# A change to a kernel

A Trainium2 kernel in raw Bass for eight cores. Each change is traced through the code before it is run; then its result is given, and at the end why.

## The inputs

From the reference program:

~~~python
kernel_name = 'mk_seq_preln_d1_jaxref_2048_f1e665'
def setup_inputs(seed: int = 0):
    np.random.seed(seed)
    _w = jnp.asarray
    def _L0_attn_setup():
        import math
        import jax, jax.numpy as jnp
        import numpy as np
        B, S, D, H, DH = (2, 2048, 2048, 16, 128)
        def _alibi_slopes(n):
            def pow2(m):
                start = 2 ** (-2 ** (-(math.log2(m) - 3)))
                return [start * start ** i for i in range(m)]
            if math.log2(n).is_integer():
                return pow2(n)
            c = 2 ** math.floor(math.log2(n))
            return pow2(c) + _alibi_slopes(2 * c)[0::2][:n - c]
        def _alibi_mask(n_heads, q_len, kv_len):
            slopes = jnp.asarray(np.array(_alibi_slopes(n_heads), dtype=np.float32))
            bias = slopes[:, None, None] * jnp.arange(kv_len, dtype=jnp.float32)[None, None, :]
            i = jnp.arange(q_len)[:, None]
            j = jnp.arange(kv_len)[None, :]
            causal = jnp.where(j > i, -jnp.inf, 0.0).astype(jnp.float32)
            return causal[None, :, :] + bias
        key = jax.random.key(seed)
        k1, k2, k3, k4, k5 = jax.random.split(key, 5)
        scale = 1.0 / math.sqrt(D)
        return {'resid_pre': jax.random.normal(k1, (B, S, D), dtype=jnp.float32), 'Wq': jax.random.normal(k2, (H * DH, D), dtype=jnp.float32) * scale, 'Wk': jax.random.normal(k3, (H * DH, D), dtype=jnp.float32) * scale, 'Wv': jax.random.normal(k4, (H * DH, D), dtype=jnp.float32) * scale, 'Wo': jax.random.normal(k5, (D, H * DH), dtype=jnp.float32) * scale}
    _L0_attn_in = _L0_attn_setup()
    def _L0_ffn_setup():
        import jax, jax.numpy as jnp
        import numpy as np
        ZERO_POINT = 128.0
        def _dequant(wq, scale):
            return (wq.astype(jnp.float32) - ZERO_POINT) * scale[:, None]
        key = jax.random.key(seed)
        ks = jax.random.split(key, 7)
        H, I = (2048, 8192)
        B, S = (2, 2048)
        hidden_state = jax.random.normal(ks[0], (B, S, H), dtype=jnp.float32)
        gate_w = jax.random.randint(ks[1], (I, H), 0, 256, dtype=jnp.int32)
        up_w = jax.random.randint(ks[2], (I, H), 0, 256, dtype=jnp.int32)
        down_w = jax.random.randint(ks[3], (H, I), 0, 256, dtype=jnp.int32)
        gate_scale = jax.random.uniform(ks[4], (I,), dtype=jnp.float32) * 0.02
        up_scale = jax.random.uniform(ks[5], (I,), dtype=jnp.float32) * 0.02
        down_scale = jax.random.uniform(ks[6], (H,), dtype=jnp.float32) * 0.02
        return {'hidden_state': hidden_state, 'gate_w': gate_w, 'gate_scale': gate_scale, 'up_w': up_w, 'up_scale': up_scale, 'down_w': down_w, 'down_scale': down_scale}
    _L0_ffn_in = _L0_ffn_setup()
    _d = {
        "L0_attn_resid_pre": _L0_attn_in["resid_pre"],
        "L0_attn_Wq": _L0_attn_in["Wq"],
        "L0_attn_Wk": _L0_attn_in["Wk"],
        "L0_attn_Wv": _L0_attn_in["Wv"],
        "L0_attn_Wo": _L0_attn_in["Wo"],
        "L0_ffn_gate_w": _L0_ffn_in["gate_w"],
        "L0_ffn_gate_scale": _L0_ffn_in["gate_scale"],
        "L0_ffn_up_w": _L0_ffn_in["up_w"],
        "L0_ffn_up_scale": _L0_ffn_in["up_scale"],
        "L0_ffn_down_w": _L0_ffn_in["down_w"],
        "L0_ffn_down_scale": _L0_ffn_in["down_scale"],
    }
    _x0 = _d["L0_attn_resid_pre"]
    _d["L0_attn_resid_pre"] = jax.random.normal(jax.random.fold_in(jax.random.key(seed), 1), (16, 2048, 2048), dtype=_x0.dtype)
    del _x0
    return _d
~~~

## The kernel

This version passes the check below. Parts that the changes do not touch are left out, as marked.

~~~python
import math
from contextlib import ExitStack
import numpy as np
import ml_dtypes
import concourse.bass as bass
import concourse.mybir as mybir
from concourse.bass_utils import run_bass_kernel_spmd
F32 = mybir.dt.float32
BF16 = mybir.dt.bfloat16
I32 = mybir.dt.int32
AX = mybir.AxisListType.X
ALU = mybir.AluOpType
AF = mybir.ActivationFunctionType
B, S, D, H, DH = 16, 2048, 2048, 16, 128
NC = 8
I = 8192
BL = B // NC
T = BL * S
DC = D // 128
ICN = I // 128
TT = T // 128
TB = T // 512
NQ = S // 128
NG = NQ // 4
TBS = S // 512
DB = D // 512
EPS = 1e-5
ISQ = 1.0 / math.sqrt(DH)
NEG = -1.0e30
CLIP = 1024.0
NHD = BL * H
NR = NHD * NQ
NU = 3 * TBS
QN = NU * 4
LNROW = NQ // 8
MAX_LAG = 1
EXP_LAG = 2
SCALE_LAG = 3
TURN_LAG = 4
V_LAG = 4
AV_LAG = 8
END_LAG = AV_LAG + 1
CH = tuple((qt + 4) // 4 for qt in range(NQ))
CH_UP = tuple(sum(CH[:qt]) for qt in range(NQ + 1))
GR = tuple((qt + 8) // 8 for qt in range(NQ))
GR_UP = tuple(sum(GR[:qt]) for qt in range(NQ + 1))
def chunks(row):
    return (row // NQ) * CH_UP[NQ] + CH_UP[row % NQ]
def groups(row):
    return (row // NQ) * GR_UP[NQ] + GR_UP[row % NQ]
def _room(qt):
    def width(lag):
        return ((qt - lag) % NQ + 1) * 128
    act = (CH[qt] * 0.18 + width(0) * 0.00083 + 0.48 + width(EXP_LAG) * 0.00084
           + GR[(qt - TURN_LAG) % NQ] * 0.17 + width(TURN_LAG) * 0.00083 + 0.3)
    dve = (CH[qt] * 0.15 + 0.1 + width(0) * 0.00106
           + 0.14 + width(MAX_LAG) * 0.00105
           + 0.35 + width(SCALE_LAG) * 0.00027 + 0.2)
    pe = 0.1 + width(0) * 0.00043 + width(TURN_LAG) * 0.00065
    if (qt - AV_LAG) % 4 == 0:
        pe += 0.21 * (((qt - AV_LAG) % NQ) + 4)
    return max(0.2, 1.1 * max(act, dve) - pe)
def _fill_table(first):
    room = [_room(qt) for qt in range(NQ)]
    total = sum(room[first:])
    table, done = [], 0.0
    for qt in range(NQ):
        steps = []
        for c in range(CH[qt]):
            if qt >= first:
                done += room[qt] / CH[qt]
            steps.append(min(QN, round(QN * done / total)))
        table.append(steps)
    table[NQ - 1][-1] = QN
    return table
FILL = _fill_table(0)
FILL_LATE = _fill_table(NQ // 2 - 2)
def filled(nh, qt, c):
    if nh == NHD - 1:
        return 0
    if qt < 0:
        return 0
    return (FILL_LATE if nh % H == H - 1 else FILL)[qt][c]
def units_in(row):
    if row < 0 or row >= NR:
        return range(0)
    nh, qt = row // NQ, row % NQ
    return range(filled(nh, qt - 1, -1) // 4, filled(nh, qt, -1) // 4)
def v_units_in(row):
    return [u for u in units_in(row) if u < TBS]
def left(n):
    nh, u = n // NU, n % NU
    if nh == 0:
        return 2 * TBS, TBS
    if u < TBS:
        return 0, nh * TBS + u + 1
    return nh * 2 * TBS + u - TBS + 1, 0
def av_group(row):
    g = row - AV_LAG
    return g // 4 if g >= 0 and g % 4 == 0 and g // 4 < NHD * NG else None
NWB = 6
PRO_EV = 2 * NQ + TBS
def pro_tile(tt, half):
    return 2 * tt + half + max(0, tt // 4 - 1)
def pro_v(tb):
    return 2 * min(4 * tb + 8, NQ) + tb
def turns(step):
    row = step - TURN_LAG
    out = [("p", g) for g in range(GR[row % NQ])] if 0 <= row < NR else []
    out += [("v", tb) for tb in v_units_in(step - V_LAG)]
    if BL > 1 and step < H * NQ:
        out += [("n", half) for half in range(2)
                if step % NQ == LNROW + 3 + half]
    return out
def in_first(turn):
    return turn == ("p", 0) or turn[0] == "n"
STEPS = NR + END_LAG
TURNS = [turns(step) for step in range(STEPS)]
TURN_UP = [PRO_EV + sum(len(t) for t in TURNS[:step]) for step in range(STEPS + 1)]
FIRST_UP = [PRO_EV + sum(in_first(k) for t in TURNS[:step] for k in t)
            for step in range(STEPS + 1)]
SECOND_UP = [sum(not in_first(k) for t in TURNS[:step] for k in t)
             for step in range(STEPS + 1)]
V_TURN = {(0, tb): pro_v(tb) + 1 for tb in range(TBS)}
N_TURN, N_FIRST = {}, {}
for _step in range(STEPS):
    for _k, (_kind, _n) in enumerate(TURNS[_step]):
        if _kind == "v":
            V_TURN[((_step - V_LAG) // NQ + 1, _n)] = TURN_UP[_step] + _k + 1
        if _kind == "n":
            N_TURN[_step // NQ] = TURN_UP[_step] + _k + 1
            N_FIRST[_step // NQ] = FIRST_UP[_step + 1]
def _alibi_slopes(n):
    def pow2(m):
        start = 2 ** (-(2 ** (-(math.log2(m) - 3))))
        return [start * start ** i for i in range(m)]
    if math.log2(n).is_integer():
        return pow2(n)
    c = 2 ** math.floor(math.log2(n))
    return pow2(c) + _alibi_slopes(2 * c)[0::2][: n - c]
def build_program():
    nc = bass.Bass("TRN2", target_bir_lowering=False)
    def dram(name, shape, dt, kind):
        return nc.dram_tensor(name, shape, dt, kind=kind).ap()
# ... lines 145 to 165 left out
    HW = D // 2
    JOBS = 6 * ICN
    JOBS_HEAD = -(-JOBS // NHD)
    def cast_job(ji):
        if ji < 4 * ICN:
            src, dst = ((wgi, wgbf), (wui, wubf))[(ji // 2) % 2]
            return src[ji // 4], dst[ji // 4], (ji % 2) * HW
        k = ji - 4 * ICN
        return wdi[k // 2], wdbf[k // 2], (k % 2) * HW
    with ExitStack() as ctx:
        def sem(name):
            return ctx.enter_context(nc.semaphore(name))
        def sems(name, n):
            return [sem(f"{name}{i}") for i in range(n)]
# ... lines 180 to 203 left out
        s_exp = sem("s_exp")
        s_rec = sem("s_rec")
        s_psc = sem("s_psc")
        s_tp = sem("s_tp")
        s_tpev = sem("s_tpev")
# ... lines 209 to 238 left out
        def sb(name, shape, dt, stack=ctx):
            return stack.enter_context(nc.sbuf_tensor(name, shape, dt))
# ... lines 241 to 254 left out
        with ExitStack() as pa:
# ... lines 256 to 260 left out
            SX = [sb(f"SX{i}", [128, max(S, D)], F32, pa) for i in range(3)]
            PP = [sb(f"PP{i}", [128, max(S, D)], BF16, pa) for i in range(3)]
            PT = sb("PT", [128, NQ, 512], BF16, pa)
# ... lines 264 to 269 left out
            pr_ps = [pa.enter_context(nc.psum_tensor(f"prps{i}", [128, 512], F32))
                     for i in range(2)]
            sc_ps = [pa.enter_context(nc.psum_tensor(f"scps{i}", [128, 512], F32))
                     for i in range(3)]
            tp_ps = [pa.enter_context(nc.psum_tensor(f"tpps{i}", [128, 8, 128], BF16))
                     for i in range(2)]
            z_ps = pa.enter_context(nc.psum_tensor("zps", [128, 512], F32))
        with ExitStack() as pbc:
# ... lines 278 to 280 left out
            with ExitStack() as pb:
# ... lines 282 to 286 left out
                o_ps = [pb.enter_context(nc.psum_tensor(f"ops{i}", [128, 512], F32))
                        for i in range(6)]
                tp2_ps = [pb.enter_context(
                    nc.psum_tensor(f"tp2ps{i}", [128, 8, 128], BF16))
                    for i in range(2)]
            with ExitStack() as pc:
# ... lines 293 to 297 left out
                ps8 = [pc.enter_context(nc.psum_tensor(f"ps8_{i}", [128, 512], F32))
                       for i in range(8)]
        def sv(j, n=1):
            return st[:, j:j + n]
        XB = SX + [xt]
        HC = DC // 2
        HS = S // 2
        LNS = 40
        def wait_attention(e):
            e.wait_ge(s_z, NHD * NG)
            e.wait_ge(s_zev, NHD * NG)
            e.wait_ge(s_tpev, FIRST_UP[STEPS])
            e.wait_ge(s_tpev1, SECOND_UP[STEPS])
            e.wait_ge(s_psc, NR)
            e.wait_ge(s_cast, JOBS)
            for i in range(2):
                e.wait_ge(s_zst[i], NHD * NG // 2 * 16)
                e.wait_ge(s_castst[i], JOBS // 2 * 16)
        def wait_norm2(e):
            e.wait_ge(s_o, TT * DB)
            e.wait_ge(s_norm2, TT)
            e.wait_ge(s_tpev2, 2 * TT)
            for i in range(3):
                e.wait_ge(s_x1st[i], len(range(i, TT, 3)) * 16)
            for i in range(2):
                e.wait_ge(s_xnst[i], TT // 2 * 16)
        with nc.Block() as block:
            @block.sync
            def _(e):
                def x_load(tt):
                    if tt >= 4:
                        e.wait_ge(s_norm, tt - 3)
                    e.dma_start(out=XB[tt % 4][:, :D],
                                in_=x[tt * 128:(tt + 1) * 128, :]
                                ).then_inc(s_xld[tt % 4], 16)
# ... lines 333 to 338 left out
                def blo_load(nh):
                    if nh >= 2:
                        e.wait_ge(s_x, chunks((nh - 1) * NQ))
                    e.dma_start(out=blo[nh % 2][:], in_=biasbi[nh % H][:, :HS]
                                ).then_inc(s_bias[nh % 2], 16)
                def bhi_load(nh):
                    if nh >= 1:
                        e.wait_ge(s_x, chunks(nh * NQ))
                    e.dma_start(out=bhi[:], in_=biasbi[nh % H][:, HS:]
                                ).then_inc(s_bhi, 16)
                def diag_load(nh, i):
                    if nh >= 1:
                        e.wait_ge(s_x, chunks((nh - 1) * NQ + (i + 1) * NQ // 2))
                    e.dma_start(out=diag[i][:],
                                in_=diagi[nh % H][:, i * HS:(i + 1) * HS]
                                ).then_inc(s_diag[i], 16)
                def z_load(zb):
                    if zb >= 2:
                        e.wait_ge(s_o, (zb - 1) * 4 * DB)
                    e.dma_start(out=z_sb[zb % 2][:],
                                in_=zs[:, :, zb * 512:(zb + 1) * 512]
                                .rearrange("h p t -> p h t")
                                ).then_inc(s_zld[zb % 2], 16)
                def xr_load(tt):
                    if tt >= 2:
                        e.wait_ge(s_oev, (tt - 1) * DB)
                    e.dma_start(out=xr[tt % 2][:],
                                in_=x[tt * 128:(tt + 1) * 128, :]
                                ).then_inc(s_xr[tt % 2], 16)
# ... lines 368 to 371 left out
                for row in range(STEPS + 1):
                    nh, qt = row // NQ, row % NQ
                    if row < NR and qt == 0:
                        if nh + 1 < NHD:
                            blo_load(nh + 1)
                        if nh >= 1:
                            bhi_load(nh)
                            diag_load(nh, 1)
                    if row < NR and qt == NQ // 2 and nh + 1 < NHD:
                        diag_load(nh + 1, 0)
                    if BL > 1 and nh < H and qt == 0:
                        tt = NQ + nh
                        e.wait_ge(s_norm, tt)
                        e.dma_start(out=xt[:], in_=x[tt * 128:(tt + 1) * 128, :]
                                    ).then_inc(s_xlds, 16)
                    if BL > 1 and nh < H and qt == LNROW + 5:
                        e.wait_ge(s_tpev, N_FIRST[nh])
                        e.dma_start(
                            out=xn1t[nh // 4][:, :, (nh % 4) * 128:
                                              (nh % 4 + 1) * 128],
                            in_=nst[:]).then_inc(s_nst, 16)
                    if BL > 1 and row == (H - 1) * NQ:
                        e.wait_ge(s_nst, (H - 1) * 16)
                        e.wait_ge(s_proj, H * NU)
                        for tb in range(TBS - 1):
                            e.dma_start(out=xnT[:, :, tb * 512:(tb + 1) * 512],
                                        in_=xn1t[tb]).then_inc(s_xn1[tb], 16)
                    if BL > 1 and row == (H - 1) * NQ + LNROW + 6:
                        e.wait_ge(s_nst, H * 16)
                        e.dma_start(out=xnT[:, :, (TBS - 1) * 512:S],
                                    in_=xn1t[TBS - 1]
                                    ).then_inc(s_xn1[TBS - 1], 16)
                    if row == min(H + 1, NHD - 1) * NQ:
                        if BL > 1:
                            e.wait_ge(s_nst, H * 16)
# ... lines 407 to 409 left out
                    g = av_group(row - 1)
                    if g is not None:
                        s, h, gq = g // (H * NG), (g // NG) % H, g % NG
                        e.wait_ge(s_zev, g + 1)
# ... lines 414 to 420 left out
                for tt in range(TT + 2):
                    if tt < TT:
# ... lines 423 to 426 left out
                        if tt + 2 < TT:
                            xr_load(tt + 2)
                        if tt % 4 == 3 and tt // 4 + 2 < TB:
                            z_load(tt // 4 + 2)
                    if tt >= 2:
# ... lines 432 to 444 left out
                def xn_load(tb):
                    if tb >= 2:
                        e.wait_ge(s_umm, (tb - 1) * ICN)
                    e.dma_start(out=xn2_sb[tb % 2][:], in_=xn2t[tb]
                                ).then_inc(s_xn[tb % 2], 16)
                def x1_load(n):
                    tb, dq, tc = n // (4 * DB), (n // 4) % DB, n % 4
                    if n >= 4:
                        e.wait_ge(s_res, n - 3)
                    e.dma_start(out=x1t[n % 4][:],
                                in_=x1s[(tb * 4 + tc) * 128:
                                        (tb * 4 + tc + 1) * 128,
                                        dq * 512:(dq + 1) * 512]
                                ).then_inc(s_x1r[n % 4], 16)
# ... lines 459 to 477 left out
            def _(e):
                def unit_bank(nh, n):
                    if nh == 0:
                        return (pr_ps + sc_ps)[n % 5]
                    return pr_ps[n % 2]
                def project(nh, u, lo, hi):
# ... lines 484 to 489 left out
                    if lo == 0:
                        e.wait_ge(s_w[w % 3], (w // 3 + 1) * 16)
                        if nh == 0:
                            if j < 2 and tb >= 2:
                                e.wait_ge(s_qkev, 2 * (tb - 2) + j + 1)
                            if j == 2 and tb >= 1:
                                e.wait_ge(s_vtev, tb)
                        if nh >= 1:
# ... lines 498 to 500 left out
                            if qk:
                                e.wait_ge(s_qkev, qk)
                        if nh >= H and nh % H == 0:
                            e.wait_ge(s_xn1[tb], 16)
                    for dc in range(lo, hi):
# ... lines 506 to 511 left out
                def fill(nh, q0, q1):
                    for q in range(q0, q1):
                        project(nh, q // 4, (q % 4) * DC // 4,
                                (q % 4 + 1) * DC // 4)
                def norm_transpose(bank, src, half):
                    for k in range(HC):
                        dc = half * HC + k
                        tp = e.transpose(out=bank[:, k, :],
                                         in_=src[:, dc * 128:(dc + 1) * 128],
                                         identity=id_bf[:])
                    tp.then_inc(s_tp, 1)
                def v_transpose(bank, nh, tb):
                    e.wait_ge(s_vtev, nh * TBS + tb + 1)
                    for k in range(4):
                        tp = e.transpose(
                            out=bank[:, k, :],
                            in_=vT[(nh * TBS + tb) % 4][:, k * 128:(k + 1) * 128],
                            identity=id_bf[:])
                    tp.then_inc(s_tp, 1)
                def p_transpose(row, g):
                    if g == 0:
                        e.wait_ge(s_tpev, FIRST_UP[row + TURN_LAG])
                    else:
                        e.wait_ge(s_tpev1, SECOND_UP[row + TURN_LAG])
                    e.wait_ge(s_psc, row + 1)
                    for k in range(min(8, row % NQ + 1 - g * 8)):
                        kc = g * 8 + k
                        tp = e.transpose(
                            out=tp_ps[g][:, k, :],
                            in_=PP[row % 3][:, kc * 128:(kc + 1) * 128],
                            identity=id_bf[:])
                    tp.then_inc(s_tp, 1)
                def other_transposes(step):
                    groups_now = sum(kind == "p" for kind, _ in TURNS[step])
                    first = FIRST_UP[step] + (groups_now >= 1)
                    second = SECOND_UP[step] + (groups_now == 2)
                    for kind, k in TURNS[step]:
                        if kind == "v":
                            e.wait_ge(s_tpev1, second)
                            v_transpose(tp_ps[1], (step - V_LAG) // NQ + 1, k)
                            second += 1
                        elif kind == "n":
                            e.wait_ge(s_tpev, first)
                            e.wait_ge(s_norm, NQ + step // NQ + 1)
                            norm_transpose(tp_ps[0], xnb, k)
                            first += 1
                def scores(row, c):
                    nh, qt = row // NQ, row % NQ
                    n = chunks(row) + c
                    w = min(512, (qt + 1) * 128 - c * 512)
                    if n >= 3:
                        e.wait_ge(s_x, n - 2)
                    e.matmul(out=sc_ps[n % 3][:, :w],
                             lhsT=qT[nh % 2][:, qt * 128:(qt + 1) * 128],
                             rhs=kT[nh % 2][:, c * 512:c * 512 + w],
                             start=True, stop=True).then_inc(s_sc, 1)
# ... lines 568 to 583 left out
                def pro_fill(tb, q0, q1):
                    e.wait_ge(s_tpev, pro_tile(4 * tb + 3, 1) + 1)
                    for q in range(q0, q1):
                        project(0, 3 * tb + q // 4, (q % 4) * DC // 4,
                                (q % 4 + 1) * DC // 4)
                e.wait_ge(s_const, 4 * 16)
                for tt in range(NQ):
                    e.wait_ge(s_norm, tt + 1)
                    for half in range(2):
                        n = pro_tile(tt, half)
                        if n >= 2:
                            e.wait_ge(s_tpev, n - 1)
                        norm_transpose(tp_ps[n % 2], PP[tt % 3], half)
                    if tt % 4 == 3 and tt >= 7:
                        n = pro_v(tt // 4 - 1)
                        e.wait_ge(s_tpev, n - 1)
# ... lines 600 to 605 left out
                for row in range(STEPS):
                    nh, qt = row // NQ, row % NQ
                    turn = row - TURN_LAG
                    groups_now = GR[turn % NQ] if 0 <= turn < NR else 0
                    if row < NR and qt % 4 == 0:
                        e.wait_ge(s_qkev, 2 * TBS if nh == 0 else
                                  nh * 2 * TBS + TBS + qt // 4 + 1)
                    for c in range(CH[qt] if row < NR else 1):
                        if row < NR:
                            scores(row, c)
                            before = filled(nh, qt, c - 1) if c else \
                                filled(nh, qt - 1, -1)
                            fill(nh + 1, before, filled(nh, qt, c))
                        if c == 0 and av_group(row) is not None:
                            values(av_group(row))
                        if c < groups_now:
                            p_transpose(turn, c)
                    if groups_now == 2 and (row >= NR or CH[qt] == 1):
                        p_transpose(turn, 1)
                    other_transposes(row)
                e.wait_ge(s_x, chunks(NR))
                e.wait_ge(s_tpev, FIRST_UP[STEPS])
                e.wait_ge(s_tpev1, SECOND_UP[STEPS])
                e.wait_ge(s_zev, NHD * NG)
                e.wait_ge(s_wo, 16)
                def norm2_transpose(tt):
                    e.wait_ge(s_norm2, tt + 1)
                    for half in range(2):
                        if tt >= 1:
                            e.wait_ge(s_tpev2, 2 * tt - 1 + half)
                        for k in range(HC):
                            dc = half * HC + k
                            tp = e.transpose(
                                out=tp2_ps[half][:, k, :],
                                in_=xnb2[tt % 2][:, dc * 128:(dc + 1) * 128],
                                identity=id_bf[:])
                        tp.then_inc(s_tp2, 1)
# ... lines 643 to 661 left out
                for tb in range(TB):
# ... lines 663 to 692 left out
                    for dq in range(DB):
# ... lines 694 to 699 left out
                        for ic in range(ICN):
                            nd = p * (ICN // DB) + ic // DB
                            if ic % DB == 0:
                                e.wait_ge(s_wd[nd % NWB],
                                          (nd // NWB + 1) * 16)
                            if dq == 0 and ic == ICN - 4:
                                e.wait_ge(s_h, (tb + 1) * ICN)
                            for tc in range(4):
# ... lines 708 to 716 left out
            def _(e):
                def ln_stats(tt, src):
                    a = LNS + (tt % 3) * 28
                    for j in range(DB):
                        e.bn_stats(out=sv(a + 6 * j, 6),
                                   in_=src[:, j * 512:(j + 1) * 512]
                                   ).then_inc(s_bn, 1)
                    e.wait_ge(s_bn, (tt + 1) * DB)
                    e.bn_aggr(out=sv(a + 24, 2), in_=sv(a, 6 * DB)
                              ).then_inc(s_stat, 1)
                def ln_apply(tt, src, dst):
                    a = LNS + (tt % 3) * 28
                    e.wait_ge(s_rstd, tt + 1)
                    e.tensor_scalar(out=dst[:, :D], in0=src[:, :D],
                                    scalar1=sv(a + 24), scalar2=sv(a + 27),
                                    op0=ALU.subtract, op1=ALU.mult
                                    ).then_inc(s_norm, 1)
                def v_copy(nh, tb, unit):
                    m = nh * TBS + tb
                    e.wait_ge(s_proj, unit + 1)
                    if m >= 4:
                        e.wait_ge(s_tp, V_TURN[((m - 4) // TBS, (m - 4) % TBS)])
                    bank = (pr_ps + sc_ps)[unit % 5] if nh == 0 else pr_ps[unit % 2]
                    e.tensor_copy(out=vT[m % 4][:], in_=bank[:]
                                  ).then_inc(s_vtev, 1)
                def pro_stats(tt):
                    e.wait_ge(s_xld[tt % 4], (tt // 4 + 1) * 16)
                    ln_stats(tt, XB[tt % 4])
                pro_stats(0)
                pro_stats(1)
                for tt in range(NQ):
                    if tt + 2 < NQ:
                        pro_stats(tt + 2)
                    if tt >= 3:
                        e.wait_ge(s_tp, pro_tile(tt - 3, 1) + 1)
                    ln_apply(tt, XB[tt % 4], PP[tt % 3])
                    if tt % 4 == 2 and tt >= 6:
                        v_copy(0, tt // 4 - 1, 3 * (tt // 4 - 1))
                v_copy(0, TBS - 1, 3 * (TBS - 1))
                def biased(row, c):
                    nh, qt = row // NQ, row % NQ
                    n = chunks(row) + c
                    w = min(512, (qt + 1) * 128 - c * 512)
                    e.wait_ge(s_relu, n + 1)
                    if c == 0:
                        if row >= 3:
                            e.wait_ge(s_exp, row - 2)
                        if qt == 0:
                            e.wait_ge(s_bias[nh % 2], (nh // 2 + 1) * 16)
                        if qt == NQ // 2:
                            e.wait_ge(s_bhi, (nh + 1) * 16)
                        if qt % (NQ // 2) == 0:
                            e.wait_ge(s_diag[qt // (NQ // 2)], (nh + 1) * 16)
                    plain = w if c + 1 < CH[qt] else w - 128
                    at = c * 512
                    if plain:
                        half = blo[nh % 2] if at < HS else bhi
                        op = e.scalar_tensor_tensor(
                            out=SX[row % 3][:, at:at + plain],
                            in0=sc_ps[n % 3][:, :plain], scalar=2.0 * CLIP,
                            in1=half[:, at % HS:at % HS + plain],
                            op0=ALU.min, op1=ALU.add)
                    if plain < w:
                        da = (qt % (NQ // 2)) * 128
                        op = e.scalar_tensor_tensor(
                            out=SX[row % 3][:, qt * 128:(qt + 1) * 128],
                            in0=sc_ps[n % 3][:, plain:w], scalar=2.0 * CLIP,
                            in1=diag[qt // (NQ // 2)][:, da:da + 128],
                            op0=ALU.min, op1=ALU.add)
                    op.then_inc(s_x, 1)
                def row_max(row):
                    e.wait_ge(s_x, chunks(row + 1))
                    if row >= 4:
                        e.wait_ge(s_exp, row - 3)
                    e.tensor_reduce(out=sv((row % 4) * 4),
                                    in_=SX[row % 3][:, :(row % NQ + 1) * 128],
                                    axis=AX, op=ALU.max, negate=True
                                    ).then_inc(s_max, 1)
                def p_scale(row):
                    a = (row % 4) * 4
                    w = (row % NQ + 1) * 128
                    e.wait_ge(s_exp, row + 1)
                    e.reciprocal(out=sv(a + 2), in_=sv(a + 1)
                                 ).then_inc(s_rec, 1)
                    e.wait_ge(s_rec, row + 1)
                    e.tensor_scalar(out=PP[row % 3][:, :w],
                                    in0=PP[row % 3][:, :w],
                                    scalar1=sv(a + 2), scalar2=None,
                                    op0=ALU.mult).then_inc(s_psc, 1)
                def p_place2(row):
                    qt = row % NQ
                    w = qt - 7
                    j = qt % 4
                    e.wait_ge(s_tp, TURN_UP[row + TURN_LAG] + 2)
                    if row // 4 >= 1:
                        e.wait_ge(s_z, row // 4)
                    e.tensor_copy(out=PT[:, 8:8 + w, j * 128:(j + 1) * 128],
                                  in_=tp_ps[1][:, :w, :]).then_inc(s_tpev1, 1)
                def v_place(n, nh, tb):
                    e.wait_ge(s_tp, n)
                    if nh >= 2:
                        e.wait_ge(s_z, (nh - 1) * NG)
                    e.tensor_copy(out=vv[nh % 2][:, tb * 4:(tb + 1) * 4, :],
                                  in_=tp_ps[1][:, :4, :]).then_inc(s_tpev1, 1)
                def z_copy(g):
                    e.wait_ge(s_z, g + 1)
                    if g >= 2:
                        e.wait_ge(s_zst[g % 2], (g // 2) * 16)
                    e.tensor_copy(out=zst[g % 2][:], in_=z_ps[:]
                                  ).then_inc(s_zev, 1)
                for row in range(STEPS):
                    nh, qt = row // NQ, row % NQ
                    for tb in v_units_in(row - 1):
                        vh = (row - 1) // NQ + 1
                        v_copy(vh, tb, vh * NU + tb)
                    if row < NR:
                        biased(row, 0)
                    if 0 <= row - MAX_LAG < NR:
                        row_max(row - MAX_LAG)
                    if row < NR and CH[qt] >= 2:
                        biased(row, 1)
                    if 0 <= row - SCALE_LAG < NR:
                        p_scale(row - SCALE_LAG)
                    turn = row - TURN_LAG
                    if 0 <= turn < NR and GR[turn % NQ] == 2:
                        p_place2(turn)
                    if row < NR:
                        for c in range(2, CH[qt]):
                            biased(row, c)
                    if av_group(row) is not None:
                        z_copy(av_group(row))
                    for k, (kind, m) in enumerate(TURNS[row]):
                        if kind == "v":
                            v_place(TURN_UP[row] + k + 1, (row - V_LAG) // NQ + 1, m)
                    if BL > 1 and nh < H and qt == LNROW:
                        e.wait_ge(s_xlds, (nh + 1) * 16)
                        ln_stats(NQ + nh, xt)
                    if BL > 1 and nh < H and qt == LNROW + 2:
                        if nh >= 1:
                            e.wait_ge(s_tp, N_TURN[nh - 1])
                        ln_apply(NQ + nh, xt, xnb)
                wait_attention(e)
                def norm2_apply(tt):
                    a = LNS + (tt % 2) * 28
                    e.wait_ge(s_rstd2, tt + 1)
                    if tt >= 2:
                        e.wait_ge(s_tp2, 2 * (tt - 1))
                    e.tensor_scalar(out=xnb2[tt % 2][:], in0=x1[tt % 3][:],
                                    scalar1=sv(a + 24), scalar2=sv(a + 27),
                                    op0=ALU.subtract, op1=ALU.mult
                                    ).then_inc(s_norm2, 1)
                for tt in range(TT):
                    a = LNS + (tt % 2) * 28
                    e.wait_ge(s_xr[tt % 2], (tt // 2 + 1) * 16)
                    if tt >= 3:
                        e.wait_ge(s_x1st[tt % 3], (tt // 3) * 16)
                    for db in range(DB):
                        n = tt * DB + db
                        e.wait_ge(s_o, n + 1)
                        e.tensor_tensor(out=x1[tt % 3][:, db * 512:(db + 1) * 512],
                                        in0=o_ps[n % 6][:],
                                        in1=xr[tt % 2][:, db * 512:(db + 1) * 512],
                                        op=ALU.add).then_inc(s_oev, 1)
                    for db in range(DB):
                        e.wait_ge(s_oev, tt * DB + db + 1)
                        e.bn_stats(out=sv(a + 6 * db, 6),
                                   in_=x1[tt % 3][:, db * 512:(db + 1) * 512]
                                   ).then_inc(s_bn2, 1)
                    e.wait_ge(s_bn2, (tt + 1) * DB)
                    if tt >= 2:
                        e.wait_ge(s_norm2, tt - 1)
                    e.bn_aggr(out=sv(a + 24, 2), in_=sv(a, 6 * DB)
                              ).then_inc(s_stat2, 1)
                    if tt >= 1:
                        norm2_apply(tt - 1)
                norm2_apply(TT - 1)
                for tb in range(TB):
                    for ic in range(ICN):
# ... lines 895 to 897 left out
                        e.scalar_tensor_tensor(
# ... lines 899 to 901 left out
                            in1=h_sb[:, ic * 512:(ic + 1) * 512],
                            op0=ALU.mult, op1=ALU.mult).then_inc(s_h, 1)
                    if tb == 0:
                        wait_norm2(e)
                        e.wait_ge(s_const, 5 * 16)
                    for dq in range(DB):
                        p = tb * DB + dq
                        e.wait_ge(s_dmm, (p + 1) * ICN)
                        for tc in range(4):
# ... lines 911 to 913 left out
                            e.tensor_tensor(
                                out=ost[n % 4][:],
                                in0=ps8[(dq % 2) * 4 + tc][:],
                                in1=dscb_sb[:, dq * 512:(dq + 1) * 512],
                                op=ALU.mult).then_inc(s_dev, 1)
                        for tc in range(4):
                            n = p * 4 + tc
# ... lines 921 to 926 left out
            def _(e):
                def ln_rstd(tt):
                    a = LNS + (tt % 3) * 28
                    e.wait_ge(s_stat, tt + 1)
                    if tt >= 3:
                        e.wait_ge(s_norm, tt - 2)
                    e.activation(out=sv(a + 26), in_=sv(a + 25), func=AF.Ln,
                                 bias=cv[:, 0:1], scale=1.0).then_inc(s_ln, 1)
                    e.wait_ge(s_ln, tt + 1)
                    e.activation(out=sv(a + 27), in_=sv(a + 26), func=AF.Exp,
                                 bias=0.0, scale=-0.5).then_inc(s_rstd, 1)
                def qk_copy(nh, j, tb, unit):
                    e.wait_ge(s_proj, unit + 1)
                    dst = (qT, kT)[j][nh % 2]
                    bank = (pr_ps + sc_ps)[unit % 5] if nh == 0 else pr_ps[unit % 2]
                    e.activation(out=dst[:, tb * 512:(tb + 1) * 512],
                                 in_=bank[:], func=AF.Copy,
                                 scale=(ISQ, 1.0)[j]).then_inc(s_qkev, 1)
                def p_place(row):
                    qt = row % NQ
                    w = min(8, qt + 1)
                    j = qt % 4
                    e.wait_ge(s_tp, TURN_UP[row + TURN_LAG] + 1)
                    if row // 4 >= 1:
                        e.wait_ge(s_z, row // 4)
                    e.activation(out=PT[:, :w, j * 128:(j + 1) * 128],
                                 in_=tp_ps[0][:, :w, :], func=AF.Copy
                                 ).then_inc(s_tpev, 1)
                def pro_v_place(tb):
                    n = pro_v(tb)
                    e.wait_ge(s_tp, n + 1)
                    e.activation(out=vv[0][:, tb * 4:(tb + 1) * 4, :],
                                 in_=tp_ps[n % 2][:, :4, :], func=AF.Copy
                                 ).then_inc(s_tpev, 1)
                def n_place(n, nh, half):
                    e.wait_ge(s_tp, n)
                    if nh >= 1:
                        e.wait_ge(s_nst, nh * 16)
                    e.activation(out=nst[:, half * HC:(half + 1) * HC, :],
                                 in_=tp_ps[0][:, :HC, :], func=AF.Copy
                                 ).then_inc(s_tpev, 1)
                def relu(row, c):
                    n = chunks(row) + c
                    w = min(512, (row % NQ + 1) * 128 - c * 512)
                    e.wait_ge(s_sc, n + 1)
                    e.activation(out=sc_ps[n % 3][:, :w], in_=sc_ps[n % 3][:, :w],
                                 func=AF.Relu, bias=CLIP, scale=1.0
                                 ).then_inc(s_relu, 1)
                def exps(row):
                    a = (row % 4) * 4
                    w = (row % NQ + 1) * 128
                    e.wait_ge(s_max, row + 1)
                    if row >= 3:
                        e.wait_ge(s_tp, TURN_UP[row - 3 + TURN_LAG]
                                  + GR[(row - 3) % NQ])
                    if row >= 4:
                        e.wait_ge(s_rec, row - 3)
                    e.activation(out=PP[row % 3][:, :w], in_=SX[row % 3][:, :w],
                                 func=AF.Exp, bias=sv(a), scale=1.0,
                                 accum_out=sv(a + 1)).then_inc(s_exp, 1)
                e.wait_ge(s_const, 4 * 16)
                ln_rstd(0)
                ln_rstd(1)
                for tt in range(NQ):
                    if tt + 2 < NQ:
                        ln_rstd(tt + 2)
                    for half in range(2):
                        n = pro_tile(tt, half)
                        e.wait_ge(s_tp, n + 1)
                        e.activation(
                            out=xnT[:, half * HC:(half + 1) * HC,
                                    tt * 128:(tt + 1) * 128],
                            in_=tp_ps[n % 2][:, :HC, :], func=AF.Copy
                        ).then_inc(s_tpev, 1)
                    tb = tt // 4 - 1
                    if tt % 4 == 3 and tt >= 7:
                        pro_v_place(tb)
                        qk_copy(0, 0, tb, 3 * tb + 1)
                    if tt % 4 == 0 and tt >= 8:
                        qk_copy(0, 1, tb - 1, 3 * (tb - 1) + 2)
                qk_copy(0, 1, TBS - 2, 3 * (TBS - 2) + 2)
                for j in range(2):
                    qk_copy(0, j, TBS - 1, 3 * (TBS - 1) + j + 1)
                pro_v_place(TBS - 1)
                for row in range(STEPS):
                    nh, qt = row // NQ, row % NQ
                    turn = row - TURN_LAG
                    for u in units_in(row - 1):
                        if u >= TBS:
                            ph = (row - 1) // NQ + 1
                            qk_copy(ph, u // TBS - 1, u % TBS, ph * NU + u)
                    if row < NR:
                        relu(row, 0)
                    if 0 <= row - EXP_LAG < NR:
                        exps(row - EXP_LAG)
                    if 0 <= turn < NR:
                        p_place(turn)
                    if row < NR:
                        for c in range(1, CH[qt]):
                            relu(row, c)
                    for k, (kind, half) in enumerate(TURNS[row]):
                        if kind == "n":
                            n_place(TURN_UP[row] + k + 1, nh, half)
                    if BL > 1 and nh < H and qt == LNROW + 1:
                        ln_rstd(NQ + nh)
                wait_attention(e)
                def norm2_place(tt):
                    for half in range(2):
                        e.wait_ge(s_tp2, 2 * tt + half + 1)
                        if tt >= 2:
                            e.wait_ge(s_xnst[tt % 2], (tt // 2) * 16)
                        e.activation(out=xs2[tt % 2][:, half * HC:(half + 1) * HC, :],
                                     in_=tp2_ps[half][:, :HC, :], func=AF.Copy
                                     ).then_inc(s_tpev2, 1)
                for tt in range(TT):
                    a = LNS + (tt % 2) * 28
                    e.wait_ge(s_stat2, tt + 1)
                    e.activation(out=sv(a + 26), in_=sv(a + 25), func=AF.Ln,
                                 bias=cv[:, 0:1], scale=1.0).then_inc(s_ln2, 1)
                    e.wait_ge(s_ln2, tt + 1)
                    e.activation(out=sv(a + 27), in_=sv(a + 26), func=AF.Exp,
                                 bias=0.0, scale=-0.5).then_inc(s_rstd2, 1)
                    if tt >= 2:
                        norm2_place(tt - 2)
                def wd_load(nd):
                    if nd >= NWB:
                        e.wait_ge(s_dmm, (nd - NWB + 1) * DB)
                    e.dma_start(out=wd_sb[nd % NWB][:], in_=wdbf[nd % ICN]
                                ).then_inc(s_wd[nd % NWB], 16)
                NWD = TB * ICN
                e.wait_ge(s_o, TT * DB)
                for tb in range(TB):
# ... lines 1059 to 1068 left out
                            norm2_place(TT - 2)
                            norm2_place(TT - 1)
                        if n == 4:
                            wait_norm2(e)
                            for nd in range(NWB):
                                wd_load(nd)
                    for nd in range(tb * ICN + NWB,
                                    min((tb + 1) * ICN + NWB, NWD)):
                        wd_load(nd)
            @block.gpsimd
            def _(e):
                def cast_load(ji):
                    src, dst, at = cast_job(ji)
                    if ji >= 2:
                        e.wait_ge(s_cast, ji - 1)
                    e.dma_start(out=cstg[ji % 2][:], in_=src[:, at:at + HW]
                                ).then_inc(s_castld[ji % 2], 16)
                def cast(ji):
                    src, dst, at = cast_job(ji)
                    e.wait_ge(s_castld[ji % 2], (ji // 2 + 1) * 16)
                    if ji >= 2:
                        e.wait_ge(s_castst[ji % 2], (ji // 2) * 16)
                    e.tensor_scalar(out=cbf[ji % 2][:], in0=cstg[ji % 2][:],
                                    scalar1=-128.0, scalar2=1.0, op0=ALU.add,
                                    op1=ALU.mult).then_inc(s_cast, 1)
                    if ji + 2 < JOBS:
                        cast_load(ji + 2)
                    e.wait_ge(s_cast, ji + 1)
                    e.dma_start(out=dst[:, at:at + HW], in_=cbf[ji % 2][:]
                                ).then_inc(s_castst[ji % 2], 16)
                def w_load(w):
                    if w >= 3:
                        ph, pj = (w - 3) // 3, w % 3
                        e.wait_ge(s_proj, ph * NU + (NU if ph == 0
                                                     else (pj + 1) * TBS))
                    e.dma_start(out=wr[w % 3][:], in_=wqkv[w % (3 * H)]
                                ).then_inc(s_w[w % 3], 16)
                e.wait_ge(s_xld[1], 16)
                for w in range(3):
                    w_load(w)
                e.wait_ge(s_xld[3], (NQ // 4) * 16)
                cast_load(0)
                cast_load(1)
                w_next = 3
                ji = 0
                for nh in range(NHD):
                    for part in range(3):
                        while w_next < min(3 * NHD, 3 * nh + 6 + part):
                            w_load(w_next)
                            w_next += 1
                        stop = min(JOBS, nh * JOBS_HEAD
                                   + (part + 1) * JOBS_HEAD // 3)
                        while ji < stop:
                            cast(ji)
                            ji += 1
                e.wait_ge(s_proj, NHD * NU)
                e.dma_start(out=wo_sb, in_=woh).then_inc(s_wo, 16)
                wait_attention(e)
                for n in range(TB * ICN):
                    ic = n % ICN
                    if n >= 3:
                        e.wait_ge(s_gmm, n - 2)
                        e.wait_ge(s_umm, n - 2)
                    e.dma_start(out=wg_sb[n % 3][:], in_=wgbf[ic]
                                ).then_inc(s_gu[n % 3], 16)
                    e.dma_start(out=wu_sb[n % 3][:], in_=wubf[ic]
                                ).then_inc(s_gu[n % 3], 16)
    return nc
def _prep_inputs(inputs):
    f = lambda name: np.asarray(inputs[name], dtype=np.float32)
    x = f("L0_attn_resid_pre")
    def heads(w):
        return w.reshape(H, 128, DC, 128).transpose(0, 3, 2, 1).reshape(H, 128, D)
    wqkv = np.stack([heads(f("L0_attn_Wv")), heads(f("L0_attn_Wq")),
                     heads(f("L0_attn_Wk"))], axis=1).reshape(3 * H, 128, D)
    woh = f("L0_attn_Wo").reshape(D, H, 128).transpose(2, 1, 0).reshape(128, H * D)
    def chunks_of(w):
        return np.ascontiguousarray(
            np.asarray(w).reshape(ICN, 128, DC, 128).transpose(0, 3, 2, 1)
        ).reshape(ICN, 128, D)
    wdi = np.ascontiguousarray(
        np.asarray(inputs["L0_ffn_down_w"]).reshape(DB, 512, ICN // DB, DB, 128)
        .transpose(0, 2, 4, 3, 1)).reshape(ICN, 128, D)
    base = {
        "wqkv": np.ascontiguousarray(wqkv),
        "woh": np.ascontiguousarray(woh),
        "wgi": chunks_of(inputs["L0_ffn_gate_w"]),
        "wui": chunks_of(inputs["L0_ffn_up_w"]),
        "wdi": wdi,
        "gsc": np.ascontiguousarray(f("L0_ffn_gate_scale").reshape(ICN, 128).T),
        "usc": np.ascontiguousarray(f("L0_ffn_up_scale").reshape(ICN, 128).T),
        "idbf": np.eye(128, dtype=ml_dtypes.bfloat16),
        "cvec": np.broadcast_to(
            np.array([EPS] + [0.0] * 7, dtype=np.float32)[None, :],
            (128, 8)).copy(),
    }
    j = np.arange(S, dtype=np.float32)
    slopes = np.array(_alibi_slopes(H), dtype=np.float32)
    base["biasbi"] = np.broadcast_to(
        (slopes[:, None] * j[None, :] - np.float32(CLIP))[:, None, :],
        (H, 128, S)).copy()
    base["dscb"] = np.broadcast_to(f("L0_ffn_down_scale")[None, :],
                                   (128, D)).copy()
    ahead = np.arange(S)[None, :] % 128 > np.arange(128)[:, None]
    base["diagi"] = np.where(ahead[None], np.float32(NEG), base["biasbi"]
                             ).astype(np.float32)
    return x, base
# ... lines 1176 to 1189 left out
~~~

## The check

Each version is built for the chip and then run in the instruction-level simulator with its race detector on. The run must end, and the outputs must be finite and agree with the reference within bounds. A version can fail by a data race, a semaphore race, a deadlock, NaN or inf, wrong values, a read of memory that it has not written, or a refusal by the build. The simulator fills memory that was never written with NaN and refuses most reads of bytes that still belong to an earlier tile.

## Change 1, to the kernel above

~~~diff
--- before.py
+++ after.py
@@ -792,17 +792,11 @@
                                     in_=SX[row % 3][:, :(row % NQ + 1) * 128],
                                     axis=AX, op=ALU.max, negate=True
                                     ).then_inc(s_max, 1)
-                def p_scale(row):
+                def p_recip(row):
                     a = (row % 4) * 4
-                    w = (row % NQ + 1) * 128
                     e.wait_ge(s_exp, row + 1)
                     e.reciprocal(out=sv(a + 2), in_=sv(a + 1)
                                  ).then_inc(s_rec, 1)
-                    e.wait_ge(s_rec, row + 1)
-                    e.tensor_scalar(out=PP[row % 3][:, :w],
-                                    in0=PP[row % 3][:, :w],
-                                    scalar1=sv(a + 2), scalar2=None,
-                                    op0=ALU.mult).then_inc(s_psc, 1)
                 def p_place2(row):
                     qt = row % NQ
                     w = qt - 7
@@ -836,7 +830,7 @@
                     if row < NR and CH[qt] >= 2:
                         biased(row, 1)
                     if 0 <= row - SCALE_LAG < NR:
-                        p_scale(row - SCALE_LAG)
+                        p_recip(row - SCALE_LAG)
                     turn = row - TURN_LAG
                     if 0 <= turn < NR and GR[turn % NQ] == 2:
                         p_place2(turn)
@@ -980,7 +974,7 @@
                         e.wait_ge(s_tp, TURN_UP[row - 3 + TURN_LAG]
                                   + GR[(row - 3) % NQ])
                     if row >= 4:
-                        e.wait_ge(s_rec, row - 3)
+                        e.wait_ge(s_psc, row - 3)
                     e.activation(out=PP[row % 3][:, :w], in_=SX[row % 3][:, :w],
                                  func=AF.Exp, bias=sv(a), scale=1.0,
                                  accum_out=sv(a + 1)).then_inc(s_exp, 1)
@@ -1109,18 +1103,24 @@
                 e.wait_ge(s_xld[3], (NQ // 4) * 16)
                 cast_load(0)
                 cast_load(1)
+                def p_scale(row):
+                    w = (row % NQ + 1) * 128
+                    e.wait_ge(s_rec, row + 1)
+                    e.tensor_scalar(out=PP[row % 3][:, :w], in0=PP[row % 3][:, :w],
+                                    scalar1=sv((row % 4) * 4 + 2), scalar2=1.0,
+                                    op0=ALU.mult, op1=ALU.mult).then_inc(s_psc, 1)
                 w_next = 3
                 ji = 0
-                for nh in range(NHD):
-                    for part in range(3):
-                        while w_next < min(3 * NHD, 3 * nh + 6 + part):
-                            w_load(w_next)
-                            w_next += 1
-                        stop = min(JOBS, nh * JOBS_HEAD
-                                   + (part + 1) * JOBS_HEAD // 3)
-                        while ji < stop:
-                            cast(ji)
-                            ji += 1
+                for step in range(NR + SCALE_LAG):
+                    nh, qt = step // NQ, step % NQ
+                    if step >= SCALE_LAG:
+                        p_scale(step - SCALE_LAG)
+                    while w_next < min(3 * NHD, 3 * nh + 6 + qt // 6):
+                        w_load(w_next)
+                        w_next += 1
+                    while ji < min(JOBS, (step + 1) * JOBS // NR):
+                        cast(ji)
+                        ji += 1
                 e.wait_ge(s_proj, NHD * NU)
                 e.dma_start(out=wo_sb, in_=woh).then_inc(s_wo, 16)
                 wait_attention(e)
~~~

### Trace

1. Hunks in order.
 - DVE: `p_scale` becomes `p_recip`. It keeps the wait on `s_exp`, the write of `sv(a + 2)` and the `s_rec` increment. The multiply on `PP[row % 3]` and the `s_psc` increment leave the queue.
 - DVE row loop: calls `p_recip(row - SCALE_LAG)`.
 - ACT `exps`: `s_rec >= row - 3` becomes `s_psc >= row - 3`.
 - Pool: gains `p_scale(row)`, which waits on `s_rec`, reads `sv((row % 4) * 4 + 2)`, multiplies `PP[row % 3]` in place and increments `s_psc`.
 - Pool loop: heads and parts become `step in range(NR + SCALE_LAG)`. Each step does a scale, then `w_load` up to `3 * nh + 6 + qt // 6`, then casts up to `(step + 1) * JOBS // NR`.

2. Legality of the new Pool multiply. `PP` is BF16 in SBUF, `st` is an SBUF column, and no PSUM operand appears. The Trainium skill's GPSIMD page bars only PSUM there. The cast in the passing code already uses `tensor_scalar` on Pool with the two-op form; the scalar here is a per-partition column.

3. Who orders the multiply's inputs? `e.wait_ge(s_rec, row + 1)` follows the reciprocal, which itself waited for `s_exp >= row + 1`. The `PP` bytes from `exps(row)` are therefore complete, and so is `sv(a + 2)`. The reader `p_transpose` keeps `e.wait_ge(s_psc, row + 1)`. The chain ACT, DVE, Pool, PE is whole.

4. Does reuse of `sv` columns still hold? Row 4 uses the columns of row 0.
 - `exps(4)` waits `s_psc >= 1`, so `p_scale(0)` has finished; it had waited for `s_rec >= 1`, so the read of `sv(1)` is past.
 - `p_recip(4)` overwrites `sv(2)` after `s_exp >= 5`, which follows that same `s_psc` wait.
 - `PP` reuse keeps the `s_tp` wait in `exps`, three rows back, and those transposes follow `s_psc`.
 No race is left here.

5. Counts. `p_scale` runs for steps 3 to 514, rows 0 to 511, giving `s_psc` = 512 = NR as `wait_attention` requires. Casts: at step 511, `512 * 384 // 512` = 384 = JOBS. Weight loads: at step 492 (nh = 30, qt = 12) the bound is min(96, 98), so all 96 are issued by step 496 at the latest.

6. Pool now carries work that PE needs at every row, yet the same in-order queue also waits on PE inside `w_load`. Can these close a cycle? For w >= 6 the wait is `s_proj >= ph * NU + (pj + 1) * TBS`, with NU = 12 and TBS = 4. Casts wait only for their own DMAs, so they always drain.

7. First trip. Step 0 loads w = 3, 4, 5, each waiting `s_proj >= 12`. Those are head 0's units, projected in the prologue, before any row needs `s_psc`. No cycle.

8. An ordinary head, nh = 0, qt = 6. The bound becomes 7, so `w_load(6)` runs: ph = 1, pj = 0, wait `s_proj >= 16`, that is, head 1's four V units, 16 quarters of fill. Pool has just done `p_scale(3)`, so `s_psc` can reach 4. PE stops at `p_transpose(4, 0)`, which waits `s_psc >= 5`. That is met in row 8 at c = 0, after `fill` up to `FILL[8][0]`.

9. `_room` worked by hand for qt 0 to 15: about 1.08, 3.82, 2.14, 2.35, 0.20, 2.35, 2.55, 2.75, 2.27, 3.31, 3.52, 3.73, 2.65, 4.55, 4.76, 4.97; total 46.99. `FILL[8][0]`: (17.24 + 0.76) * 48 / 46.99 = 18.4, so 18. Since 18 >= 16, the four units are complete before PE stops, and Pool is released. `exps` up to row 7 are allowed by `s_psc` = 4, so DVE and ACT can carry PE that far.

10. The other loads of an ordinary head. At qt = 12, w = 7 waits for eight units, 32 quarters. Pool has scaled through row 9, so PE stops in row 14, c = 0, with (37.26 + 1.19) * 48 / 46.99 = 39 quarters done. At the next head's qt = 0, the third load needs all 48, done by row 15, while PE could run to row 18. Both close.

11. The table differs for nh % H == H - 1: `filled` picks `FILL_LATE = _fill_table(NQ // 2 - 2)`, with first = 6. Nothing is filled in rows 0 to 5, and total = 46.99 - 11.94 = 35.05. Head nh = 15 is such a head and is not the last, since NHD = 32.

12. Head 15, step 246 (qt = 6). Pool runs `p_scale(243)`, so `s_psc` reaches 244. The bound becomes 3 * 15 + 6 + 1 = 52, and w = 51 is next, because up to qt = 5 the bound was 51. `w_load(51)`: ph = 48 // 3 = 16, pj = 0, wait `s_proj >= 16 * 12 + 4` = 196. Before head 15's fill, `s_proj` is 192 for heads 0 to 15.

13. How far does PE get? In row 248, c = 0, `fill(16, ..., FILL_LATE[8][0])` goes to (2.55 + 2.75 + 0.76) * 48 / 35.05 = 8.3, so 8 quarters: two units, `s_proj` = 194. The increment's own line in `project` is left out, but `v_copy` waits `s_proj >= unit + 1`, one per unit. Sixteen quarters are first reached only around qt = 10.

14. PE then meets `p_transpose(244, 0)` in row 248, with `e.wait_ge(s_psc, row + 1)` = 245. That increment comes from `p_scale(244)`, at Pool step 247, behind the stuck `w_load(51)`. Pool waits for 196, PE can give 194; PE waits for 245, Pool can give 244. Could another engine raise either count? `s_psc` is incremented only by the new Pool `p_scale`, and projections are PE work. The cycle holds whatever the timing, and the margin of eight quarters is far beyond rounding in step 9.

15. Why the old order escaped this: Pool was allowed to sit in the same weight wait because DVE produced `s_psc`. The change puts that increment behind it.

16. Forecast. The data ordering of the moved multiply closes in steps 3 and 4, and heads 0 to 14 pass their loads. At head 15 the late fill table leaves Pool and PE waiting on each other on every schedule, so the run should stop there in a deadlock.

Verdict before the run: it deadlocks (chance of passing: 4 in 100).

### Result

The version deadlocked.

~~~text
DeadlockException: Deadlock detected!
simulate(): machine quiescent with 5 timeline(s) still parked — deadlock:
  Core 0: PE waits for PL, PL waits for PE.
  Core 0: PE is stuck at I-10774 (EventSemaphore, just before kernel.py:539): s_psc (Sem138) is 244 and must be >= 245. PL I-72438 (TensorScalarPtr, kernel.py:1109) would add 1, but comes 10 instructions after I-72428, where PL is stuck; 267 more instructions would add to it.
  Core 0: PL is stuck at I-72428 (EventSemaphore, just before kernel.py:1098): s_proj (Sem124) is 194 and must be >= 196. PE I-10804 (Matmult, kernel.py:506) would add 1, but comes 30 instructions after I-10774, where PE is stuck; 189 more instructions would add to it.
  Core 0: DVE is stuck at I-53591 (EventSemaphore, just before kernel.py:774): s_relu (Sem133) is 613 and must be >= 614. ACT I-64274 (Activation, kernel.py:966) would add 1, but comes 4 instructions after I-64270, where ACT is stuck; 666 more instructions would add to it.
  Core 0: ACT is stuck at I-64270 (EventSemaphore, just before kernel.py:946): s_tp (Sem139) is 492 and must be >= 493. PE I-10779 (Matmult, kernel.py:539) would add 1, but comes 5 instructions after I-10774, where PE is stuck; 467 more instructions would add to it.
  Core 0: SP is stuck at I-396 (EventSemaphore, just before kernel.py:414): s_zev (Sem143) is 60 and must be >= 61. DVE I-53599 (TensorCopy, kernel.py:819) would add 1, but comes 8 instructions after I-53591, where DVE is stuck; 67 more instructions would add to it.
~~~

## Trying a fix

Step 14 found this cycle. PE's `s_psc`, 244 against 245, is the `p_scale(244)` increment behind Pool's `w_load(51)`; Pool's `s_proj`, 194 against 196, is the fill behind PE. `qt // 6` opens that load too early, so the loads must open later.

~~~diff
--- before.py
+++ after.py
@@ -1116,5 +1116,6 @@
                     if step >= SCALE_LAG:
                         p_scale(step - SCALE_LAG)
-                    while w_next < min(3 * NHD, 3 * nh + 6 + qt // 6):
+                    while w_next < min(3 * NHD, 3 * nh + 6 + (qt >= 10)
+                                       + (qt >= 13)):
                         w_load(w_next)
                         w_next += 1
~~~

After Pool's scale in step s, PE can fill through the first chunk of row s + 2. The late table gives about 25 quarters there for qt = 10, against 16, and about 42 for qt = 13, against 32. The third load follows all 48. V weights still arrive before the next head fills, and every count is unchanged. The remaining risk is a fault after head 15 that the deadlock hid, or a dependence in the left-out lines. Chance of passing: 90 in 100.

The patched version passed the check.

The run confirms that the later bounds free both queues through the last head; on a chip it was not run. The patch cures the cycle and keeps the move to Pool, but the loads have less lead time. Both openings are later than the late table needs. For the load that waits for eight units, 12 already gave 36 quarters against 32. For the load that waits for four units, 9 already gave about 21 quarters against 16. "about 25 quarters" is nearer 26 and "about 42" nearer 43.

## Why change 1 failed

The rule comes from the Trainium skill's PSUM page: GpSimd's queue is strict FIFO, so a blocked weight load holds every later increment on it. In the passing kernel DVE raised `s_psc`, so Pool's weight wait could not hold it. A chip would be harmed too: the waits are real, and the skill's page on debugging hangs lists unsatisfiable semaphore waits as a cause.

The trace in hindsight. The forecast was right, by the real cause. Steps 12 to 14 decided it.

Step 6 has one false clause: "Casts wait only for their own DMAs". `cast_load` also has `e.wait_ge(s_cast, ji - 1)` and `cast` has `e.wait_ge(s_cast, ji + 1)`. Those counts come from Pool's own earlier casts, so the casts still drain.

Step 13 inferred the `s_proj` increment, left out of `project`, from `v_copy`; the message's count bears that out. The run got to head 15, so the loads of heads 0 to 14 passed as steps 8 and 10 argued. The data ordering in steps 3 and 4 is supported in the simulator by the patched version's pass.

To carry over. When work that another engine waits for every row moves onto an in-order queue, take each wait already on that queue and count whether its producer can reach it before needing the moved work. Repeat the count for every schedule table, here `FILL_LATE` as well as `FILL`.
